# Rebalancing the fp16 high/low split of the normalised activations and the layer-1 gated products across Vector, Scalar and GpSimd

A Trainium2 kernel in raw Bass, reviewed for correctness before it was run.

## The reference

~~~python
import numpy as np
import jax
import jax.numpy as jnp
def _softmax(x, axis=-1):
    return jax.nn.softmax(x, axis=axis)
def _gelu(x):
    return jax.nn.gelu(x, approximate=True)
def _silu(x):
    return jax.nn.silu(x)
def _sigmoid(x):
    return jax.nn.sigmoid(x)
def _layernorm(x, axis=-1, eps=1e-05):
    m = jnp.mean(x, axis=axis, keepdims=True)
    v = jnp.var(x, axis=axis, keepdims=True)
    return (x - m) / jnp.sqrt(v + eps)
def _scatter_add(tgt, idx, src, axis=0):
    return tgt.at[idx].add(src)
def _segment_sum(src, seg, n):
    return jax.ops.segment_sum(src, seg, n)
kernel_name = 'mk_conv_preact_d2_conv_nhwc128_r2_2c2d84'
def setup_inputs(seed: int=0):
    np.random.seed(seed)
    _w = jnp.asarray
    def _rec_inputs():
        import jax
        import jax.numpy as jnp
        _gk = jax.random.key(seed)
        x = -0.000125 + 0.9999 * jax.random.normal(jax.random.fold_in(_gk, 1), (1, 256, 256, 64), jnp.float32)
        return x
    x = _rec_inputs()
    def _L0_conv_setup():
        import jax, jax.numpy as jnp
        import numpy as np
        EPS = 1e-05
        def _ln(x, w, b):
            mu = jnp.mean(x, axis=-1, keepdims=True)
            var = jnp.var(x, axis=-1, keepdims=True)
            return (x - mu) * jax.lax.rsqrt(var + EPS) * w + b
        key = jax.random.key(seed)
        ks = jax.random.split(key, 10)
        B, N, C_Z, C_H = (1, 256, 64, 64)
        s = 0.02
        return {'z': jax.random.normal(ks[0], (B, N, N, C_Z), dtype=jnp.float32), 'mask': jnp.ones((B, N, N), dtype=jnp.float32), 'ln_in_w': jnp.ones((C_Z,), jnp.float32), 'ln_in_b': jnp.zeros((C_Z,), jnp.float32), 'w_ap': jax.random.normal(ks[1], (C_Z, C_H), jnp.float32) * s, 'b_ap': jnp.zeros((C_H,), jnp.float32), 'w_ag': jax.random.normal(ks[2], (C_Z, C_H), jnp.float32) * s, 'b_ag': jnp.ones((C_H,), jnp.float32), 'w_bp': jax.random.normal(ks[3], (C_Z, C_H), jnp.float32) * s, 'b_bp': jnp.zeros((C_H,), jnp.float32), 'w_bg': jax.random.normal(ks[4], (C_Z, C_H), jnp.float32) * s, 'b_bg': jnp.ones((C_H,), jnp.float32), 'w_g': jax.random.normal(ks[5], (C_Z, C_Z), jnp.float32) * s, 'b_g': jnp.ones((C_Z,), jnp.float32), 'w_z': jax.random.normal(ks[6], (C_H, C_Z), jnp.float32) * s, 'b_z': jnp.zeros((C_Z,), jnp.float32), 'ln_out_w': jnp.ones((C_H,), jnp.float32), 'ln_out_b': jnp.zeros((C_H,), jnp.float32)}
    _L0_conv_all = _L0_conv_setup()
    _L0_conv_in = {k: v for k, v in _L0_conv_all.items() if k in ('mask', 'ln_in_w', 'ln_in_b', 'w_ap', 'b_ap', 'w_ag', 'b_ag', 'w_bp', 'b_bp', 'w_bg', 'b_bg', 'w_g', 'b_g', 'w_z', 'b_z', 'ln_out_w', 'ln_out_b')}
    del _L0_conv_all
    def _L1_conv_setup():
        import jax, jax.numpy as jnp
        import numpy as np
        EPS = 1e-05
        AXIS = 1
        def _sparse_norm(x, alpha, beta):
            m = jnp.mean(x)
            v = jnp.var(x)
            nv = jax.lax.stop_gradient((x - m) * jax.lax.rsqrt(v + EPS))
            return alpha * nv + beta
        def _lin(x, W, b):
            return jnp.einsum('bijc,oc->bijo', x, W) + b
        key = jax.random.key(seed)
        ks = jax.random.split(key, 8)
        L, Cin, Cd = (256, 64, 64)
        g = 1.0 / np.sqrt(2.0)
        std_proj = g * np.sqrt(2.0 / (Cin + Cd))
        std_gate = np.sqrt(2.0 / (Cin + Cd))
        def w(k, o, i, s):
            return (jax.random.normal(k, (o, i), jnp.float32) * s).astype(jnp.float32)
        return {'z': jax.random.normal(ks[0], (1, L, L, Cin), jnp.float32), 'alpha_in': jnp.ones((1,), jnp.float32), 'beta_in': jnp.zeros((1,), jnp.float32), 'W_la': w(ks[1], Cd, Cin, std_proj), 'b_la': jnp.zeros((Cd,), jnp.float32), 'W_ga': w(ks[2], Cd, Cin, std_gate), 'b_ga': jnp.zeros((Cd,), jnp.float32), 'W_lb': w(ks[3], Cd, Cin, std_proj), 'b_lb': jnp.zeros((Cd,), jnp.float32), 'W_gb': w(ks[4], Cd, Cin, std_gate), 'b_gb': jnp.zeros((Cd,), jnp.float32), 'alpha_o': jnp.ones((1,), jnp.float32), 'beta_o': jnp.zeros((1,), jnp.float32), 'W_go': w(ks[5], Cin, Cin, std_gate), 'b_go': jnp.zeros((Cin,), jnp.float32), 'W_lo': w(ks[6], Cin, Cd, std_proj), 'b_lo': jnp.zeros((Cin,), jnp.float32)}
    _L1_conv_all = _L1_conv_setup()
    _L1_conv_in = {k: v for k, v in _L1_conv_all.items() if k in ('alpha_in', 'beta_in', 'W_la', 'b_la', 'W_ga', 'b_ga', 'W_lb', 'b_lb', 'W_gb', 'b_gb', 'alpha_o', 'beta_o', 'W_go', 'b_go', 'W_lo', 'b_lo')}
    del _L1_conv_all
    return {'x': x, 'L0_conv_mask': _L0_conv_in['mask'], 'L0_conv_ln_in_w': _L0_conv_in['ln_in_w'], 'L0_conv_ln_in_b': _L0_conv_in['ln_in_b'], 'L0_conv_w_ap': _L0_conv_in['w_ap'], 'L0_conv_b_ap': _L0_conv_in['b_ap'], 'L0_conv_w_ag': _L0_conv_in['w_ag'], 'L0_conv_b_ag': _L0_conv_in['b_ag'], 'L0_conv_w_bp': _L0_conv_in['w_bp'], 'L0_conv_b_bp': _L0_conv_in['b_bp'], 'L0_conv_w_bg': _L0_conv_in['w_bg'], 'L0_conv_b_bg': _L0_conv_in['b_bg'], 'L0_conv_w_g': _L0_conv_in['w_g'], 'L0_conv_b_g': _L0_conv_in['b_g'], 'L0_conv_w_z': _L0_conv_in['w_z'], 'L0_conv_b_z': _L0_conv_in['b_z'], 'L0_conv_ln_out_w': _L0_conv_in['ln_out_w'], 'L0_conv_ln_out_b': _L0_conv_in['ln_out_b'], 'L1_conv_alpha_in': _L1_conv_in['alpha_in'], 'L1_conv_beta_in': _L1_conv_in['beta_in'], 'L1_conv_W_la': _L1_conv_in['W_la'], 'L1_conv_b_la': _L1_conv_in['b_la'], 'L1_conv_W_ga': _L1_conv_in['W_ga'], 'L1_conv_b_ga': _L1_conv_in['b_ga'], 'L1_conv_W_lb': _L1_conv_in['W_lb'], 'L1_conv_b_lb': _L1_conv_in['b_lb'], 'L1_conv_W_gb': _L1_conv_in['W_gb'], 'L1_conv_b_gb': _L1_conv_in['b_gb'], 'L1_conv_alpha_o': _L1_conv_in['alpha_o'], 'L1_conv_beta_o': _L1_conv_in['beta_o'], 'L1_conv_W_go': _L1_conv_in['W_go'], 'L1_conv_b_go': _L1_conv_in['b_go'], 'L1_conv_W_lo': _L1_conv_in['W_lo'], 'L1_conv_b_lo': _L1_conv_in['b_lo']}
def reference(x, L0_conv_mask, L0_conv_ln_in_w, L0_conv_ln_in_b, L0_conv_w_ap, L0_conv_b_ap, L0_conv_w_ag, L0_conv_b_ag, L0_conv_w_bp, L0_conv_b_bp, L0_conv_w_bg, L0_conv_b_bg, L0_conv_w_g, L0_conv_b_g, L0_conv_w_z, L0_conv_b_z, L0_conv_ln_out_w, L0_conv_ln_out_b, L1_conv_alpha_in, L1_conv_beta_in, L1_conv_W_la, L1_conv_b_la, L1_conv_W_ga, L1_conv_b_ga, L1_conv_W_lb, L1_conv_b_lb, L1_conv_W_gb, L1_conv_b_gb, L1_conv_alpha_o, L1_conv_beta_o, L1_conv_W_go, L1_conv_b_go, L1_conv_W_lo, L1_conv_b_lo):
    import jax
    import jax.numpy as jnp
    def _L0_conv_ref(z, mask, ln_in_w, ln_in_b, w_ap, b_ap, w_ag, b_ag, w_bp, b_bp, w_bg, b_bg, w_g, b_g, w_z, b_z, ln_out_w, ln_out_b):
        import jax, jax.numpy as jnp
        import numpy as np
        EPS = 1e-05
        def _ln(x, w, b):
            mu = jnp.mean(x, axis=-1, keepdims=True)
            var = jnp.var(x, axis=-1, keepdims=True)
            return (x - mu) * jax.lax.rsqrt(var + EPS) * w + b
        m = mask[..., None]
        zn = _ln(z, ln_in_w, ln_in_b)
        a = m * jax.nn.sigmoid(zn @ w_ag + b_ag) * (zn @ w_ap + b_ap)
        b = m * jax.nn.sigmoid(zn @ w_bg + b_bg) * (zn @ w_bp + b_bp)
        p = jnp.einsum('bikc,bjkc->bijc', a, b)
        x = _ln(p, ln_out_w, ln_out_b) @ w_z + b_z
        g = jax.nn.sigmoid(zn @ w_g + b_g)
        return x * g
    def _L1_conv_ref(z, alpha_in, beta_in, W_la, b_la, W_ga, b_ga, W_lb, b_lb, W_gb, b_gb, alpha_o, beta_o, W_go, b_go, W_lo, b_lo):
        import jax, jax.numpy as jnp
        import numpy as np
        EPS = 1e-05
        AXIS = 1
        def _sparse_norm(x, alpha, beta):
            m = jnp.mean(x)
            v = jnp.var(x)
            nv = jax.lax.stop_gradient((x - m) * jax.lax.rsqrt(v + EPS))
            return alpha * nv + beta
        def _lin(x, W, b):
            return jnp.einsum('bijc,oc->bijo', x, W) + b
        zn = _sparse_norm(z, alpha_in, beta_in)
        a = jax.nn.sigmoid(_lin(zn, W_ga, b_ga)) * _lin(zn, W_la, b_la)
        b = jax.nn.sigmoid(_lin(zn, W_gb, b_gb)) * _lin(zn, W_lb, b_lb)
        if AXIS == 1:
            k = jnp.einsum('bitc,bjtc->bijc', a, b)
        else:
            k = jnp.einsum('btic,btjc->bijc', a, b)
        kn = _sparse_norm(k, alpha_o, beta_o)
        return jax.nn.sigmoid(_lin(zn, W_go, b_go)) * _lin(kn, W_lo, b_lo)
    def _gn(v, G=32, eps=1e-05):
        B_, H_, W_, C_ = v.shape
        g = v.reshape(B_, H_, W_, G, C_ // G)
        m = jnp.mean(g, axis=(1, 2, 4), keepdims=True)
        s = jnp.var(g, axis=(1, 2, 4), keepdims=True)
        return ((g - m) / jnp.sqrt(s + eps)).reshape(v.shape)
    def _ln_c(v, eps=1e-06):
        m = jnp.mean(v, axis=-1, keepdims=True)
        s = jnp.var(v, axis=-1, keepdims=True)
        return (v - m) / jnp.sqrt(s + eps)
    def _ln_t(v, eps=1e-05):
        m = jnp.mean(v, axis=-1, keepdims=True)
        s = jnp.var(v, axis=-1, keepdims=True)
        return (v - m) / jnp.sqrt(s + eps)
    def _to_tokens(v):
        B_, H_, W_, C_ = v.shape
        return v.reshape(B_, H_ * W_, C_)
    def _from_tokens(t, like):
        return t.reshape(like.shape)
    x = x + _L0_conv_ref(_gn(x), L0_conv_mask, L0_conv_ln_in_w, L0_conv_ln_in_b, L0_conv_w_ap, L0_conv_b_ap, L0_conv_w_ag, L0_conv_b_ag, L0_conv_w_bp, L0_conv_b_bp, L0_conv_w_bg, L0_conv_b_bg, L0_conv_w_g, L0_conv_b_g, L0_conv_w_z, L0_conv_b_z, L0_conv_ln_out_w, L0_conv_ln_out_b)
    x = x + _L1_conv_ref(_gn(x), L1_conv_alpha_in, L1_conv_beta_in, L1_conv_W_la, L1_conv_b_la, L1_conv_W_ga, L1_conv_b_ga, L1_conv_W_lb, L1_conv_b_lb, L1_conv_W_gb, L1_conv_b_gb, L1_conv_alpha_o, L1_conv_beta_o, L1_conv_W_go, L1_conv_b_go, L1_conv_W_lo, L1_conv_b_lo)
    return x
_drawn_inputs = setup_inputs
def setup_inputs(seed=0):
    import zlib
    import numpy as np
    out = dict(_drawn_inputs(seed))
    spreads = {'L0_conv_ln_in_w': (1.0, 0.6),
     'L0_conv_ln_in_b': (0.0, 0.1),
     'L0_conv_b_ap': (0.0, 0.1),
     'L0_conv_b_ag': (1.0, 0.6),
     'L0_conv_b_bp': (0.0, 0.1),
     'L0_conv_b_bg': (1.0, 0.6),
     'L0_conv_b_g': (1.0, 0.6),
     'L0_conv_b_z': (0.0, 0.1),
     'L0_conv_ln_out_w': (1.0, 0.2),
     'L0_conv_ln_out_b': (0.0, 0.461),
     'L1_conv_b_la': (0.0, 0.1),
     'L1_conv_b_ga': (0.0, 0.671),
     'L1_conv_b_lb': (0.0, 0.1),
     'L1_conv_b_gb': (0.0, 0.54),
     'L1_conv_b_go': (0.0, 0.436),
     'L1_conv_b_lo': (0.0, 0.1)}
    factors = {'L0_conv_w_ag': 29.796, 'L0_conv_w_bg': 26.196, 'L0_conv_w_g': 8.0}
    for name, (base, spread) in spreads.items():
        noise = np.random.default_rng([zlib.crc32(name.encode()), seed]).standard_normal(out[name].shape)
        drawn = base * np.exp(spread * noise) if base else spread * noise
        out[name] = jnp.asarray(drawn.astype(out[name].dtype))
    for name, factor in factors.items():
        out[name] = (out[name] * factor).astype(out[name].dtype)
    return out
~~~

## The kernel before

This version passed the check below.

Parts that the change does not touch are left out, as marked.

~~~python
import numpy as np
from contextlib import ExitStack
import concourse.bass as bass
from concourse import mybir
ROWS = 256
COLS = 256
CH = 64
P = 128
ROW = 2 * CH
GR = 4
NG = ROWS // GR
BANK = 512
CHUNK = 16
NQ = CH // CHUNK
LOAD_ROWS = 16
LOAD_SLOTS = 4
LG = LOAD_ROWS // GR
BR = 32
BG = BR // GR
NB = ROWS // BR
HR = 16
HG = HR // GR
HS = 4
AHEAD = 4
SPREAD_LAG = 5
TG = 16
NT = NG // TG
QW = 4 * 2 * CHUNK
W_G = NQ * QW
W_Z = W_G + ROW
W_N = W_Z + ROW
EPS = 1e-5
Z_SCALE = 2.0 ** 8
W_TOP = 2.0 ** 13
SEL = 32 * 2 + 2 + 2 * (TG - 1) + 30
C_ID, C_GM, C_ONES, C_E0, C_NE0, C_N = 0, 128, 256, 384, 385, 386
L_CM, L_DROP, L_SEL, L_ECOL, L_BSEL, L_N = 0, 128, 256, 384, 512, 640
V_LNW, V_LNB, V_OW, V_OB, V_AI, V_BI, V_AO, V_BO, V_N = range(9)
def build(nc, x, mask, w0, w1, bias0, bias1, vecs, consts, norm_consts, spread, ones3, out):
# ... lines 40 to 42 left out
    ALU = mybir.AluOpType
    ACT = mybir.ActivationFunctionType
# ... lines 45 to 47 left out
    p_dram = nc.dram_tensor("p_scratch", [P, CH // 2, 2 * ROWS * 2], f32, kind="Internal").ap()
    p_blocks = p_dram.rearrange("p c (q r e) -> p (c q) (r e)", q=2, e=2)
    ctx = ExitStack()
    with ctx:
        def sb(name, cols, dt=f32):
            return ctx.enter_context(nc.sbuf_tensor(name, [P, cols], dt))
        def sem(name):
            return ctx.enter_context(nc.semaphore(name))
        XT_ALL = sb("XT_ALL", NG * BANK)
        XT = XT_ALL[:, :].rearrange("p (r n) -> p r n", n=P)
        halves = XT_ALL[:, :].bitcast(f16)
        AB = sb("AB", 2 * 2 * CHUNK * ROWS)
        CF = sb("CF", C_N)
        RAW = sb("RAW", W_N)
        EFF = sb("EFF", W_N)
        BROW = sb("BROW", ROW, bf16)
        ONES3 = sb("ONES3", P, bf16)
        MS = sb("MS", 2 * BANK)
        S1 = sb("S1", BANK)
        WK = sb("WK", 7 * BANK)
        REC = sb("REC", 6 * NG)
        rows_tmp = sb("rows_tmp", 2 * ROWS // 4)
        VEC = sb("VEC", V_N)
        T = sb("T", 24)
        PS = ctx.enter_context(nc.psum_tensor("PS", [P, 8, BANK], f32))
        w_hi, w_lo = (EFF[:, 0:W_Z].bitcast(f16)[:, i * W_Z:(i + 1) * W_Z] for i in range(2))
        def half(g, i):
            return halves[:, ds(g * (2 * BANK) + i * BANK, BANK)]
        ident = CF[:, C_ID:C_ID + P]
        group_mean = CF[:, C_GM:C_GM + P]
        ones = CF[:, C_ONES:C_ONES + P]
        bias_all = RAW[:, 0:W_Z]
        shift_all = EFF[:, W_Z:W_N]
        xs = AB[:, 0:LOAD_SLOTS * LOAD_ROWS * ROW].rearrange("p (s r m) -> p s r m", s=LOAD_SLOTS, m=ROW)
        at = LOAD_SLOTS * LOAD_ROWS * ROW
        def part(n):
            nonlocal at
            at += n
            return AB[:, at - n:at]
        zn = xs.rearrange("p s r m -> p (s r m)")[:, 0:4 * BANK].rearrange("p (s n) -> p s n", s=4)
        NCF = part(L_N)
        maskn = part(2 * COLS)
        brow0 = part(W_N)
        spread_sb = part(TG * P // 2).bitcast(bf16)
        sq = part(2 * BANK).rearrange("p (s n) -> p s n", s=2)
        ve, sd, rt, tmp = (part(BANK) for _ in range(4))
        parts3 = part(BANK // 2).bitcast(bf16)
        cs = part(P)
        wW = part(W_N)
        lnb_col = part(P)
        lnb_all = part(P)
        diag = part(P)
        assert at <= 2 * 2 * CHUNK * ROWS
        ab = AB[:, :].rearrange("p (q k r) -> p q k r", q=2, r=ROWS)
        ptb = AB[:, 0:2 * CH * BR * 2].rearrange("p (s m n) -> p s m n", s=2, n=2 * BR)
        xb = AB[:, 2 * CH * BR * 2:4 * CH * BR * 2].rearrange("p (s r m) -> p s r m", s=HS, m=ROW)
        sig = WK[:, 0:4 * 256].rearrange("p (s t k) -> p s t k", s=4, k=2 * CHUNK)
        st = WK[:, 1024:1024 + 4 * BANK].rearrange("p (s n e) -> p s n e", s=2, e=2)
        sqp = WK[:, 6 * BANK:7 * BANK]
        biased = [WK[:, 0:BANK], WK[:, BANK:2 * BANK], WK[:, 6 * BANK:7 * BANK], S1[:, :]]
        pn = WK[:, 0:2 * BANK].rearrange("p (s r m) -> p s r m", s=2, m=ROW)
# ... lines 109 to 125 left out
        mask_ready = sem("mask_ready")
        dve_step = sem("dve_step")
        dve_chain = sem("dve_chain")
        s1_done = sem("s1_done")
        small_in = sem("small_in")
        small_out = sem("small_out")
        var_ready = sem("var_ready")
        std_ready = sem("std_ready")
        norm_ready = sem("norm_ready")
        folded = sem("folded")
        hi_done = sem("hi_done")
        lo_done = sem("lo_done")
        biases_ready = sem("biases_ready")
        weights_ready = sem("weights_ready")
        mm1_done = sem("mm1_done")
        zc_done = sem("zc_done")
        sq_ready = sem("sq_ready")
        mm2_done = sem("mm2_done")
        rb_zero = sem("rb_zero")
        rb_ready = sem("rb_ready")
        bc_done = sem("bc_done")
        zn_done = sem("zn_done")
        proj_done = [sem(f"proj_done{layer}") for layer in range(2)]
        sig_done = sem("sig_done")
        msk_done = sem("msk_done")
        bias_added = sem("bias_added")
        gate_bias_added = sem("gate_bias_added")
        prod_done = [sem(f"prod_done{layer}") for layer in range(2)]
        ein_done = sem("ein_done")
        st_ready = sem("st_ready")
        sqp_ready = sem("sqp_ready")
        acc_done = sem("acc_done")
        p_stored = [sem(f"p_stored{s}") for s in range(2)]
        p_in = [sem(f"p_in{s}") for s in range(2)]
        xb_in = [sem(f"xb_in{s}") for s in range(HS)]
        xb_stored = [sem(f"xb_stored{s}") for s in range(HS)]
        pn_done = sem("pn_done")
        tb_done = sem("tb_done")
        pt_ready = sem("pt_ready")
# ... lines 165 to 169 left out
        x1tr_done = sem("x1tr_done")
        x1back_done = sem("x1back_done")
        x1t_ready = sem("x1t_ready")
        N_CONSTS = 6
        block = ctx.enter_context(nc.Block())
        def rounds(eng, body, n, peeled, last=None):
            for i in range(peeled):
                body(i)
            with eng.Fori(peeled, n if last is None else n - 1) as i:
                body(i)
            if last is not None:
                last(n - 1)
        def reached(eng, semaphore, value):
            if not isinstance(value, int) or value > 0:
                eng.wait_ge(semaphore, value)
        @block.sync
        def _(sp):
            def load_x(row, s):
                for h in range(2):
                    sp.dma_start(xs[:, s, h * LOAD_ROWS // 2:(h + 1) * LOAD_ROWS // 2, :],
                                 x_tok[:, ds(row + h * LOAD_ROWS // 2, LOAD_ROWS // 2), :]).then_inc(xs_in[s], 16)
            sp.dma_start(CF[:, :], consts).then_inc(ident_in, 16)
            load_x(0 * LOAD_ROWS, 0)
            load_x(1 * LOAD_ROWS, 1)
            sp.dma_start(maskn.rearrange("p (h c) -> p h c", h=2),
                         mask[0].rearrange("(h p) c -> p h c", h=2)).then_inc(mask_in, 16)
            load_x(2 * LOAD_ROWS, 2)
            load_x(3 * LOAD_ROWS, 3)
            with sp.Fori(1, ROWS // LOAD_ROWS // LOAD_SLOTS) as t4:
                for s in range(LOAD_SLOTS):
                    row = sp.snap(t4 * (LOAD_SLOTS * LOAD_ROWS) + s * LOAD_ROWS)
# ... lines 201 to 205 left out
            for layer in range(2):
# ... lines 207 to 222 left out
                def load_rows(row, s):
                    for h in range(2):
                        sp.dma_start(xb[:, s, h * HR // 2:(h + 1) * HR // 2, :],
                                     x_tok[:, ds(row + h * HR // 2, HR // 2), :]).then_inc(xb_in[s], 16)
                def store_rows(row, s):
                    sp.dma_start(out_tok[:, ds(row, HR), :], xb[:, s]).then_inc(xb_stored[s], 16)
                with sp.Fori(0, NQ - 1) as q:
                    for pair in range(CHUNK // 2):
# ... lines 231 to 278 left out
        def _(pe):
            def mm(dst, lhsT, rhs, start=True, stop=True):
                return nc.tensor.matmul(dst, lhsT, rhs, start=start, stop=stop)
            pe.wait_ge(ident_in, 16)
            def transpose_loads(t4):
                for s in range(LOAD_SLOTS):
                    for u in range(LG):
# ... lines 286 to 289 left out
                        for r in range(GR):
                            last = nc.tensor.transpose(PS[:, g % 4, r * P:(r + 1) * P], xs[:, s, u * GR + r, :], ident)
                        last.then_inc(tr_done, 1)
            transpose_loads(0)
            pe.wait_ge(mask_in, 16)
            for q in range(2):
                for h in range(2):
                    src = maskn.rearrange("p (h c q) -> p h q c", h=2, q=2)[:, h, q]
                    last = nc.tensor.transpose(PS[:, 7, (2 * q + h) * P:(2 * q + h + 1) * P], src, ident)
            last.then_inc(mask_tr, 1)
            with pe.Fori(1, ROWS // LOAD_ROWS // LOAD_SLOTS) as t4:
                transpose_loads(t4)
            smalls = [0]
            def small(pairs):
                smalls[0] += 1
                pe.wait_ge(small_in, smalls[0])
                for args in pairs:
                    last = mm(*args)
                last.then_inc(small_out, 1)
            pe.wait_ge(mask_ready, 1)
            small([(PS[:, 7, 0:1], group_mean, T[:, 0:1])])
# ... lines 311 to 330 left out
            def round_(t):
                spread = 0
                for u in range(TG + 1):
# ... lines 334 to 337 left out
                    if u >= 1:
                        v = u - 1
                        pe.wait_ge(sq_ready, t * TG + (v + 1))
                        if v == 0:
                            reached(pe, var_ready, t + 1)
                        s0 = L_SEL + 30 - 2 * v
                        mm(PS[0:96, 4, :], NCF[:, s0:s0 + 96], sq[:, v % 2], v == 0, v == TG - 1).then_inc(mm2_done, 1)
                    if isinstance(t, int) and t == 0:
                        if u == SPREAD_LAG:
# ... lines 347 to 355 left out
            for layer in range(2):
                free = sqp_ready if layer == 0 else st_ready
                def rows_times(bank, g, r, layer, column):
                    dst = bank[:, r * QW:(r + 1) * QW]
                    if layer == 1:
                        return mm(dst, XT[:, g * GR + r, :], EFF[:, ds(column, QW)])
                    hi, lo = (half(g, i)[:, r * P:(r + 1) * P] for i in range(2))
                    mm(dst, hi, w_hi[:, ds(column, QW)], True, False)
                    mm(dst, hi, w_lo[:, ds(column, QW)], False, False)
                    return mm(dst, lo, w_hi[:, ds(column, QW)], False, True)
                def project(q, g):
                    bank = PS[:, g % 4, :]
                    n = q * NG + (g - 3)
                    if layer == 0:
                        reached(pe, prod_done[0], n)
                    else:
                        reached(pe, bias_added, n)
                    for r in range(GR):
                        last = rows_times(bank, g, r, layer, q * QW)
                    last.then_inc(proj_done[layer], 1)
                def chunk(q):
                    for g in range(AHEAD, NG):
                        project(q, g)
                    for g in range(AHEAD):
                        project(q + 1, g)
                    pe.wait_ge(prod_done[layer], q * NG + NG)
                    for c in range(CHUNK):
                        reached(pe, free, q * CHUNK + (max(c - 3, 0) + CH * layer))
                        for jq in range(2):
                            for kq in range(2):
                                last = mm(PS[:, 4 + c % 4, jq * ROWS:(jq + 1) * ROWS],
                                          ab[:, kq, 2 * c + 1, jq::2], ab[:, kq, 2 * c, :], kq == 0, kq == 1)
                        last.then_inc(ein_done, 1)
                pe.wait_ge(folded, layer + 1)
                if layer == 0:
                    pe.wait_ge(lo_done, AHEAD)
                for g in range(AHEAD):
                    project(0, g)
                if layer == 0:
                    for u in range(TG):
                        spread_rstd(NT - 1, u)
                    pe.wait_ge(lo_done, NG)
                else:
                    pe.wait_ge(brow1_in, 16)
                    small([(PS[:, 5, :], shift_all, RAW[:, 0:BANK], True, False),
                           (PS[:, 5, :], ones[0:2, :], brow1[0:2, 0:BANK], False, True),
                           (PS[:, 6, 0:P], shift_all, RAW[:, W_G:W_Z], True, False),
                           (PS[:, 6, 0:P], ones[0:2, :], brow1[0:2, W_G:W_Z], False, True),
                           (PS[:, 6, P:2 * P], ones[0:2, :], brow1[0:2, W_Z:W_N])])
                    pe.wait_ge(biases_ready, 1)
                rounds(pe, chunk, NQ, 1 - layer)
                if layer == 1:
                    small([(PS[:, 7, 0:1], ones, T[:, 0:1])])
                    small([(PS[:, 7, 2:3], ones, T[:, 3:4])])
                w_out = (EFF if layer == 0 else RAW)[:, W_Z:W_N]
                base = NG * layer
                pe.wait_ge(free, CH * (layer + 1) if layer == 1 else CH)
                for step in range(NG + 3):
                    g = step
                    if g < NG:
                        pe.wait_ge(pn_done, base + g + 1)
                        reached(pe, pt_ready, base + g - 1)
                        for r in range(GR):
                            last = nc.tensor.transpose(PS[:, 4 + g % 2, r * P:(r + 1) * P], pn[:, g % 2, r, :], ident)
                        last.then_inc(tb_done, 1)
                    if AHEAD <= g < NG:
                        pe.wait_ge(sg_done if layer == 0 else gate_bias_added, g - 1)
                        for r in range(GR):
                            last = rows_times(PS[:, g % 2, :], g, r, layer, W_G)
                        last.then_inc(g_done, 1)
                    g = step - 1
                    if 0 <= g < NG:
# ... lines 428 to 431 left out
                        for r in range(GR):
                            last = mm(bank[:, r * P:(r + 1) * P], pt[:, g % 2, r * P:(r + 1) * P], w_out,
                                      False, r == GR - 1)
                        last.then_inc(z_done, 1)
                    g = step - 3
                    if layer == 0 and 0 <= g < NG:
# ... lines 438 to 441 left out
                        for r in range(GR):
                            row = g * GR + r
                            last = nc.tensor.transpose(PS[:, 2 + g % 2, r * P:(r + 1) * P],
                                                       xb[:, row // HR % HS, row % HR, :], ident)
                        last.then_inc(x1tr_done, 1)
                    g = step - 1
                    if layer == 1 and 0 <= g < NG:
# ... lines 449 to 452 left out
                        for r in range(GR):
                            last = nc.tensor.transpose(PS[:, 2 + g % 2, r * P:(r + 1) * P], XT[:, g * GR + r, :], ident)
                        last.then_inc(x1back_done, 1)
                if layer == 0:
                    pe.wait_ge(x1t_ready, NG)
# ... lines 458 to 461 left out
        def _(act):
            def transposed(t4):
                for g in range(LG * LOAD_SLOTS):
                    n = t4 * (LG * LOAD_SLOTS) + g
                    act.wait_ge(tr_done, n + 1)
                    nc.scalar.activation(XT[:, ds(n * GR, GR), :].rearrange("p r n -> p (r n)"), PS[:, g % 4, :],
                                         ACT.Copy).then_inc(xt_ready, 1)
            transposed(0)
            act.wait_ge(mask_tr, 1)
            nc.scalar.activation(maskT.rearrange("p q r -> p (q r)"), PS[:, 7, :], ACT.Copy).then_inc(mask_ready, 1)
            with act.Fori(1, ROWS // LOAD_ROWS // LOAD_SLOTS) as t4:
                transposed(t4)
            def root(n, dst, src):
                act.wait_ge(var_ready, n)
                nc.scalar.activation(dst, src, ACT.Sqrt).then_inc(std_ready, 1)
            root(1, T[:, 5:6], T[:, 4:5])
            act.wait_ge(norm_ready, 1)
            def centred(t):
                for u in range(TG):
                    n = t * TG + u
                    act.wait_ge(mm1_done, n + 1)
                    nc.scalar.activation(XT[:, ds(n * GR, GR), :].rearrange("p r n -> p (r n)"), PS[:, u % 4, :],
                                         ACT.Identity, bias=T[:, 15:16], scale=CF[:, C_NE0:C_NE0 + 1]
                                         ).then_inc(zc_done, 1)
                    reached(act, mm2_done, n - 1)
                    nc.scalar.activation(sq[:, u % 2], PS[:, u % 4, :], ACT.Square, bias=T[:, 14:15]
                                         ).then_inc(sq_ready, 1)
                root(t + 2, sd[0:96, :], ve[0:96, :])
            centred(0)
            with act.Fori(1, NT) as t:
                centred(t)
            for layer in range(2):
                base = NQ * NG * layer
                def gates(q, g4):
                    for u in range(4):
                        n = q * NG + (g4 * 4 + u)
                        if layer == 0:
                            act.wait_ge(proj_done[0], n + 1)
                            reached(act, prod_done[0], n - 3)
                            nc.scalar.activation(
                                sig[:, u], PS[:, u, :].rearrange("p (t k) -> p t k", k=4 * CHUNK)[:, :, 0:2 * CHUNK],
                                ACT.Sigmoid, scale=T[:, 22:23]).then_inc(sig_done, 1)
                        else:
                            act.wait_ge(bias_added, n + 1)
                            tile = biased[u].rearrange("p (t k) -> p t k", k=4 * CHUNK)[:, :, 0:2 * CHUNK]
                            nc.scalar.activation(tile, tile, ACT.Sigmoid).then_inc(sig_done, 1)
                def chunk(q, last=False):
                    with act.Fori(1, NG // 4) as g4:
                        gates(q, g4)
                    if not last:
                        gates(q + 1, 0)
                    for c in range(CHUNK):
                        s = (c // 2) % 2
                        act.wait_ge(ein_done, q * CHUNK + (c + 1 + CH * layer))
                        if c % 2 == 0:
                            reached(act, p_stored[s], q * (16 * CHUNK // 4) + 16 * (c // 4 + CH // 4 * layer))
                            reached(act, acc_done, q * CHUNK + (max(c - 2, 0) + CH * layer))
                        nc.scalar.activation(st[:, s, :, c % 2], PS[:, 4 + c % 4, :], ACT.Copy).then_inc(st_ready, 1)
                        if layer == 0:
                            reached(act, acc_done, q * CHUNK + c)
# ... lines 522 to 527 left out
                else:
                    root(NT + 5, T[:, 5:6], T[:, 4:5])
                act.wait_ge(weights_ready, layer + 1)
                for s in range(2):
                    act.wait_ge(p_stored[s], 16 * (CH // 4) * (layer + 1))
                def finish_steps(g0, n_steps, lo):
                    for k in range(n_steps):
                        g = g0 + k
                        if lo[0] <= k < lo[1]:
                            act.wait_ge(tb_done, g + (1 + base))
                            reached(act, z_done, g + (base - 1))
                            if layer == 1:
                                nc.scalar.activation(pt[:, k % 2], PS[:, 4 + k % 2, :], ACT.Identity,
                                                     bias=T[:, 8:9], scale=T[:, 6:7]).then_inc(pt_ready, 1)
                            else:
# ... lines 543 to 545 left out
                                if ahead:
                                    act.wait_ge(proj_done[0], NQ * NG + g + 1)
                                else:
                                    act.wait_ge(g_done, g - (AHEAD - 1))
                                reached(act, xadd_done, g - 3)
                                nc.scalar.activation(sg[k % 4], PS[:, k if ahead else k % 2, :], ACT.Sigmoid,
                                                     scale=T[:, 22:23]).then_inc(sg_done, 1)
                        if layer == 1 and lo[2] <= k < lo[3]:
                            act.wait_ge(gate_bias_added, g)
                            tile = sg[(k - 1) % 4]
                            nc.scalar.activation(tile, tile, ACT.Sigmoid).then_inc(sg_done, 1)
                        if layer == 0 and lo[2] <= k < lo[3]:
                            h = g - 4
                            act.wait_ge(x1tr_done, h + 1)
                            nc.scalar.activation(XT[:, ds(h * GR, GR), :].rearrange("p r n -> p (r n)"),
                                                 PS[:, 2 + k % 2, :], ACT.Copy).then_inc(x1t_ready, 1)
                first = 4 if layer == 0 else 1
                finish_steps(0, 16, (0, 16, first, 16))
                with act.Fori(1, NG // 16) as i:
                    finish_steps(i * 16, 16, (0, 16, 0, 16))
                finish_steps(NG, first, (0, 0, 0, first))
                if layer == 0:
                    root(NT + 3, T[:, 5:6], T[:, 4:5])
                    root(NT + 4, T[:, 17:18], T[:, 16:17])
        @block.gpsimd
        def _(pool):
            with pool.Fori(0, NG // 8) as t:
                for u in range(8):
                    n = t * 8 + u
                    pool.wait_ge(hi_done, n + 1)
                    nc.gpsimd.tensor_tensor(half(n, 1), zn[:, u % 4], half(n, 0), ALU.subtract).then_inc(lo_done, 1)
            with pool.Fori(0, NQ) as q:
                with pool.Fori(0, NG // 8) as g8:
                    for u in range(8):
                        pool.wait_ge(sig_done, q * NG + (g8 * 8 + (u + 1)))
                        rows = maskT[:, :, ds(g8 * (8 * GR) + u * GR, GR)].rearrange("p q r -> p r q")
                        tile = sig[:, u % 4].rearrange("p (r q) k -> p r q k", q=2)
                        nc.gpsimd.tensor_tensor(tile, tile, rows.unsqueeze(3).to_broadcast([P, GR, 2, 2 * CHUNK]),
                                                ALU.mult).then_inc(msk_done, 1)
            with pool.Fori(0, NB // 2) as b2:
                for s in range(HS):
                    pool.wait_ge(xb_in[s], b2 * 32 + 32)
                    for u in range(HG):
                        g = s * HG + u
                        pool.wait_ge(y_done, b2 * (2 * BG) + (g + 1))
                        rows = xb[:, s, u * GR:(u + 1) * GR, :].rearrange("p r m -> p (r m)")
                        nc.gpsimd.tensor_tensor(rows, rows, sg[g % 4], ALU.add).then_inc(xadd_done, 1)
            def products(q, g4):
                for u in range(4):
                    n = q * NG + (g4 * 4 + u)
                    pool.wait_ge(sig_done, n + (1 + NQ * NG))
                    v = biased[u].rearrange("p (r q k) -> p q k r", q=2, k=4 * CHUNK)
                    nc.gpsimd.tensor_tensor(ab[:, :, :, ds(g4 * (4 * GR) + u * GR, GR)], v[:, :, 2 * CHUNK:4 * CHUNK, :],
                                            v[:, :, 0:2 * CHUNK, :], ALU.mult).then_inc(prod_done[1], 1)
            with pool.Fori(0, NQ) as q:
                pool.wait_ge(ein_done, q * CHUNK + CH)
                products(q, 0)
                with pool.Fori(1, NG // 4) as g4:
                    products(q, g4)
        @block.vector
        def _(dve):
# ... lines 607 to 617 left out
            V = nc.vector
# ... lines 619 to 627 left out
            def group_norm(n):
# ... lines 629 to 633 left out
                answer()
                V.tensor_scalar(col(4), PS[:, 7, 2:3], EPS, None, ALU.add).then_inc(var_ready, 1)
                step(rsqrt(col(6), col(4), col(5), n, col(7)))
                step(V.scalar_tensor_tensor(col(8), col(2), -1.0, col(6), ALU.mult, ALU.mult))
# ... lines 638 to 659 left out
            dve.wait_ge(consts_in, 16 * N_CONSTS)
            V.tensor_scalar(cs, NCF[:, L_CM:L_CM + P], col(6), None, ALU.mult).then_inc(small_in, 1)
            answer()
            step(V.tensor_copy(col(14), PS[:, 7, 4:5]))
# ... lines 664 to 666 left out
            step(V.tensor_scalar(wW[:, W_Z:W_N], RAW[:, W_Z:W_N], VEC[:, V_OW:V_OW + 1], None, ALU.mult))
            step(V.tensor_scalar(lnb_col, NCF[:, L_ECOL:L_ECOL + P], VEC[:, V_LNB:V_LNB + 1], None, ALU.mult))
            V.tensor_scalar(lnb_all, ones, VEC[:, V_OB:V_OB + 1], None, ALU.mult).then_inc(small_in, 1)
            answer()
            w_all = wW[:, 0:W_Z]
            step(V.tensor_copy(wW[:, 0:BANK], PS[:, 5, :]))
            step(V.tensor_copy(wW[:, W_G:W_Z], PS[:, 6, 0:P]))
            step(V.tensor_copy(EFF[:, W_Z:W_N], PS[:, 6, P:2 * P]))
            step(V.tensor_reduce(col(20), w_all, mybir.AxisListType.X, ALU.max, apply_absolute_value=True))
            V.tensor_scalar(diag, ident, col(20), None, ALU.mult).then_inc(small_in, 1)
            answer()
            step(V.tensor_reduce(col(20), PS[:, 7, P:2 * P], mybir.AxisListType.X, ALU.max))
            step(V.tensor_scalar(col(20), col(20), 1e-30, None, ALU.max))
            step(V.reciprocal(col(21), col(20)))
            step(V.tensor_scalar(col(22), col(20), 1.0 / (W_TOP * Z_SCALE), None, ALU.mult))
            step(V.tensor_scalar(MS[:, 0:BANK], MS[:, 0:BANK], col(22), None, ALU.mult))
            step(V.tensor_scalar(w_all, w_all, col(21), W_TOP, ALU.mult, ALU.mult))
            step(V.tensor_copy(w_hi, w_all))
            step(V.tensor_tensor(w_lo, w_all, w_hi, ALU.subtract))
            split3(BROW[:, :], PS[:, 6, 2 * P:3 * P], lambda ins: final(ins, folded, 1))
            def normalise(t):
                dve.wait_ge(mm2_done, t * TG + TG)
                V.tensor_scalar(ve[0:96, :], PS[0:96, 4, :], EPS, None, ALU.add).then_inc(var_ready, 1)
                dve.wait_ge(std_ready, t + 2)
                r, w = rt[0:96, :], tmp[0:96, :]
                chain(t, V.reciprocal(r, sd[0:96, :]))
                chain(t, V.scalar_tensor_tensor(w, r, -0.5, r, ALU.mult, ALU.mult))
                chain(t, V.tensor_tensor(w, w, ve[0:96, :], ALU.mult))
                chain(t, V.scalar_tensor_tensor(r, w, 1.5, r, ALU.add, ALU.mult))
                reached(dve, bc_done, t * TG)
                chain(t, V.tensor_copy(parts3[0:96, :], r))
                chain(t, V.tensor_tensor(r[32:64, :], r[32:64, :], parts3[32:64, :], ALU.subtract))
                chain(t, V.tensor_tensor(r[64:96, :], r[64:96, :], parts3[64:96, :], ALU.subtract))
                chain(t, V.tensor_copy(parts3[32:64, :], r[32:64, :]))
                chain(t, V.tensor_copy(parts3[64:96, :], r[64:96, :]))
                chain(t, V.tensor_tensor(r[64:96, :], r[64:96, :], parts3[64:96, :], ALU.subtract))
                V.tensor_copy(parts3[64:96, :], r[64:96, :]).then_inc(rb_ready, 1)
                for u in range(TG):
                    n = t * TG + u
                    dve.wait_ge(bc_done, n + 1)
                    reached(dve, lo_done, n - 3)
                    V.tensor_tensor(zn[:, u % 4], XT[:, ds(n * GR, GR), :].rearrange("p r n -> p (r n)"),
                                    PS[:, 5 + u % 2, :], ALU.mult).then_inc(zn_done, 1)
                    if u > 0:
                        high(n - 1, (u - 1) % 4)
                high(t * TG + TG - 1, (TG - 1) % 4)
            def high(n, slot):
                dve.wait_ge(zn_done, n + 1)
                V.tensor_copy(half(n, 0), zn[:, slot]).then_inc(hi_done, 1)
            CHAIN = 10
            made = [0]
            def chain(t, ins):
                made[0] += 1
                ins.then_inc(dve_chain, 1)
                dve.wait_ge(dve_chain, t * CHAIN + made[0])
            def normalise_round(t):
                made[0] = 0
                normalise(t)
                assert made[0] == CHAIN
            rounds(dve, normalise_round, NT, 1)
            for layer in range(2):
                def products(q, g4):
                    for u in range(4):
                        n = q * NG + (g4 * 4 + u)
                        dve.wait_ge(msk_done, n + 1)
                        v = PS[:, u, :].rearrange("p (r q k) -> p q k r", q=2, k=4 * CHUNK)
                        w = sig[:, u].rearrange("p (r q) k -> p q k r", q=2)
                        V.tensor_tensor(ab[:, :, :, ds(g4 * (4 * GR) + u * GR, GR)], v[:, :, 2 * CHUNK:4 * CHUNK, :],
                                        w, ALU.mult).then_inc(prod_done[0], 1)
                def add_biases(q, g4):
                    for u in range(4):
                        n = q * NG + (g4 * 4 + u)
                        dve.wait_ge(proj_done[1], n + 1)
                        reached(dve, prod_done[1], n - 3)
                        bias = bias_all[:, ds(q * QW, QW)].unsqueeze(1).to_broadcast([P, GR, QW])
                        V.tensor_tensor(biased[u].rearrange("p (r m) -> p r m", m=QW),
                                        PS[:, u, :].rearrange("p (r m) -> p r m", m=QW), bias, ALU.add
                                        ).then_inc(bias_added, 1)
                def chunk(q, last=False):
                    if layer == 0:
                        with dve.Fori(0, NG // 4) as g4:
                            products(q, g4)
                    else:
                        with dve.Fori(1, NG // 4) as g4:
                            add_biases(q, g4)
                        if not last:
                            add_biases(q + 1, 0)
                    for c in range(CHUNK):
                        s = (c // 2) % 2
                        dve.wait_ge(st_ready, q * CHUNK + (c + 1 + CH * layer))
                        if layer == 0:
                            reached(dve, acc_done, q * CHUNK + c)
                            V.tensor_tensor(S1[:, :], S1[:, :], st[:, s, :, c % 2], ALU.add).then_inc(s1_done, 1)
                            dve.wait_ge(sqp_ready, q * CHUNK + (c + 1))
                            dve.wait_ge(s1_done, q * CHUNK + (c + 1))
                            V.tensor_tensor(S2, S2, sqp, ALU.add).then_inc(acc_done, 1)
                        else:
                            V.bn_stats(REC[:, ds((q * CHUNK + c) * 6, 6)], st[:, s, :, c % 2]).then_inc(acc_done, 1)
                if layer == 0:
                    rounds(dve, chunk, NQ, 1)
                else:
                    add_biases(0, 0)
                    rounds(dve, chunk, NQ, 0, lambda q: chunk(q, last=True))
                dve.wait_ge(acc_done, CH * (layer + 1))
                if layer == 0:
# ... lines 772 to 774 left out
                    V.tensor_scalar(var, var, 0.0, EPS, ALU.max, ALU.add).then_inc(var_ready, 1)
                    dve.wait_ge(std_ready, NT + 2)
                    def rstd_rows(i):
                        def rows(tile):
# ... lines 779 to 800 left out
                def finish_steps(g0, n_steps, lo):
                    for k in range(n_steps):
# ... lines 803 to 821 left out
                        if layer == 1 and lo[4] <= k < lo[5]:
# ... lines 823 to 826 left out
                            for h in gates:
                                ahead = isinstance(h, int) and h < AHEAD
                                place = h if ahead else (k - 1)
                                if ahead:
                                    dve.wait_ge(proj_done[1], NQ * NG + h + 1)
                                else:
                                    dve.wait_ge(g_done, h + (1 + NG - 2 * AHEAD))
# ... lines 834 to 862 left out
                if layer == 0:
# ... lines 864 to 880 left out
                    final(V.tensor_scalar(EFF[:, 0:W_Z], RAW[:, 0:W_Z], col(6), None, ALU.mult), folded, 2)
                    V.tensor_scalar(shift_all, ones, col(8), None, ALU.mult).then_inc(small_in, 1)
                    answer()
                    step(V.tensor_copy(bias_all[:, 0:BANK], PS[:, 5, :]))
# ... lines 885 to 915 left out
def kernel(**inputs):
# ... lines 917 to 955 left out
    args = [nc.dram_tensor(n, v.shape, mybir.dt.from_np(v.dtype), kind="ExternalInput").ap()
            for n, v in arrays.items()]
    out = nc.dram_tensor("out", (1, ROWS, COLS, CH), mybir.dt.float32, kind="ExternalOutput").ap()
# ... lines 959 to 962 left out
~~~

## The change

The change takes work off the busiest engine in two phases. The `zn` ring grows from four to eight slots. In the last normalisation round the Scalar engine makes the fp16 high halves, while GpSimd and Vector share the low halves through `LOWS_V`. In layer 1, GpSimd keeps three of every four gated products and Vector takes the fourth, one group late, inside `add_biases`. The new semaphores `lo_done_v` and `prod_done_v` count the work Vector takes over.

~~~diff
--- before.py
+++ after.py
@@ -83,9 +83,9 @@
         def part(n):
             nonlocal at
             at += n
             return AB[:, at - n:at]
-        zn = xs.rearrange("p s r m -> p (s r m)")[:, 0:4 * BANK].rearrange("p (s n) -> p s n", s=4)
+        zn = xs.rearrange("p s r m -> p (s r m)")[:, 0:8 * BANK].rearrange("p (s n) -> p s n", s=8)
         NCF = part(L_N)
         maskn = part(2 * COLS)
         brow0 = part(W_N)
         spread_sb = part(TG * P // 2).bitcast(bf16)
@@ -134,8 +134,9 @@
         norm_ready = sem("norm_ready")
         folded = sem("folded")
         hi_done = sem("hi_done")
         lo_done = sem("lo_done")
+        lo_done_v = sem("lo_done_v")
         biases_ready = sem("biases_ready")
         weights_ready = sem("weights_ready")
         mm1_done = sem("mm1_done")
         zc_done = sem("zc_done")
@@ -148,8 +149,9 @@
         proj_done = [sem(f"proj_done{layer}") for layer in range(2)]
         sig_done = sem("sig_done")
         msk_done = sem("msk_done")
         bias_added = sem("bias_added")
+        prod_done_v = sem("prod_done_v")
         gate_bias_added = sem("gate_bias_added")
         prod_done = [sem(f"prod_done{layer}") for layer in range(2)]
         ein_done = sem("ein_done")
         st_ready = sem("st_ready")
@@ -178,8 +180,11 @@
             with eng.Fori(peeled, n if last is None else n - 1) as i:
                 body(i)
             if last is not None:
                 last(n - 1)
+        LOWS_V = [u for u in range(TG) if u % 3 == 1]
+        def low_count(u):
+            return NG - TG + sum(v not in LOWS_V for v in range(u + 1))
         def reached(eng, semaphore, value):
             if not isinstance(value, int) or value > 0:
                 eng.wait_ge(semaphore, value)
         @block.sync
@@ -377,9 +382,13 @@
                     for g in range(AHEAD, NG):
                         project(q, g)
                     for g in range(AHEAD):
                         project(q + 1, g)
-                    pe.wait_ge(prod_done[layer], q * NG + NG)
+                    if layer == 0:
+                        pe.wait_ge(prod_done[0], q * NG + NG)
+                    else:
+                        pe.wait_ge(prod_done[1], q * (NG // 4 * 3) + NG // 4 * 3)
+                        pe.wait_ge(prod_done_v, q * (NG // 4) + NG // 4)
                     for c in range(CHUNK):
                         reached(pe, free, q * CHUNK + (max(c - 3, 0) + CH * layer))
                         for jq in range(2):
                             for kq in range(2):
@@ -393,9 +402,10 @@
                     project(0, g)
                 if layer == 0:
                     for u in range(TG):
                         spread_rstd(NT - 1, u)
-                    pe.wait_ge(lo_done, NG)
+                    pe.wait_ge(lo_done, low_count(TG - 1))
+                    pe.wait_ge(lo_done_v, len(LOWS_V))
                 else:
                     pe.wait_ge(brow1_in, 16)
                     small([(PS[:, 5, :], shift_all, RAW[:, 0:BANK], True, False),
                            (PS[:, 5, :], ones[0:2, :], brow1[0:2, 0:BANK], False, True),
@@ -489,8 +499,12 @@
                 root(t + 2, sd[0:96, :], ve[0:96, :])
             centred(0)
             with act.Fori(1, NT) as t:
                 centred(t)
+            for u in range(TG):
+                n = NG - TG + u
+                act.wait_ge(zn_done, n + 1)
+                nc.scalar.activation(half(n, 0), zn[:, u % 8], ACT.Copy).then_inc(hi_done, 1)
             for layer in range(2):
                 base = NQ * NG * layer
                 def gates(q, g4):
                     for u in range(4):
@@ -568,13 +582,17 @@
                     root(NT + 3, T[:, 5:6], T[:, 4:5])
                     root(NT + 4, T[:, 17:18], T[:, 16:17])
         @block.gpsimd
         def _(pool):
-            with pool.Fori(0, NG // 8) as t:
+            def low(n, u):
+                pool.wait_ge(hi_done, n + 1)
+                nc.gpsimd.tensor_tensor(half(n, 1), zn[:, u % 8], half(n, 0), ALU.subtract).then_inc(lo_done, 1)
+            with pool.Fori(0, (NG - TG) // 8) as t:
                 for u in range(8):
-                    n = t * 8 + u
-                    pool.wait_ge(hi_done, n + 1)
-                    nc.gpsimd.tensor_tensor(half(n, 1), zn[:, u % 4], half(n, 0), ALU.subtract).then_inc(lo_done, 1)
+                    low(t * 8 + u, u)
+            for u in range(TG):
+                if u not in LOWS_V:
+                    low(NG - TG + u, u)
             with pool.Fori(0, NQ) as q:
                 with pool.Fori(0, NG // 8) as g8:
                     for u in range(8):
                         pool.wait_ge(sig_done, q * NG + (g8 * 8 + (u + 1)))
@@ -590,9 +608,9 @@
                         pool.wait_ge(y_done, b2 * (2 * BG) + (g + 1))
                         rows = xb[:, s, u * GR:(u + 1) * GR, :].rearrange("p r m -> p (r m)")
                         nc.gpsimd.tensor_tensor(rows, rows, sg[g % 4], ALU.add).then_inc(xadd_done, 1)
             def products(q, g4):
-                for u in range(4):
+                for u in range(3):
                     n = q * NG + (g4 * 4 + u)
                     pool.wait_ge(sig_done, n + (1 + NQ * NG))
                     v = biased[u].rearrange("p (r q k) -> p q k r", q=2, k=4 * CHUNK)
                     nc.gpsimd.tensor_tensor(ab[:, :, :, ds(g4 * (4 * GR) + u * GR, GR)], v[:, :, 2 * CHUNK:4 * CHUNK, :],
@@ -683,9 +701,9 @@
             step(V.tensor_scalar(w_all, w_all, col(21), W_TOP, ALU.mult, ALU.mult))
             step(V.tensor_copy(w_hi, w_all))
             step(V.tensor_tensor(w_lo, w_all, w_hi, ALU.subtract))
             split3(BROW[:, :], PS[:, 6, 2 * P:3 * P], lambda ins: final(ins, folded, 1))
-            def normalise(t):
+            def normalise(t, last=False):
                 dve.wait_ge(mm2_done, t * TG + TG)
                 V.tensor_scalar(ve[0:96, :], PS[0:96, 4, :], EPS, None, ALU.add).then_inc(var_ready, 1)
                 dve.wait_ge(std_ready, t + 2)
                 r, w = rt[0:96, :], tmp[0:96, :]
@@ -703,14 +721,30 @@
                 V.tensor_copy(parts3[64:96, :], r[64:96, :]).then_inc(rb_ready, 1)
                 for u in range(TG):
                     n = t * TG + u
                     dve.wait_ge(bc_done, n + 1)
-                    reached(dve, lo_done, n - 3)
-                    V.tensor_tensor(zn[:, u % 4], XT[:, ds(n * GR, GR), :].rearrange("p r n -> p (r n)"),
+                    if last and u >= 8:
+                        if u - 8 in LOWS_V:
+                            dve.wait_ge(lo_done_v, LOWS_V.index(u - 8) + 1)
+                        else:
+                            dve.wait_ge(lo_done, low_count(u - 8))
+                    else:
+                        reached(dve, lo_done, n - 7)
+                    V.tensor_tensor(zn[:, u % 8], XT[:, ds(n * GR, GR), :].rearrange("p r n -> p (r n)"),
                                     PS[:, 5 + u % 2, :], ALU.mult).then_inc(zn_done, 1)
-                    if u > 0:
-                        high(n - 1, (u - 1) % 4)
-                high(t * TG + TG - 1, (TG - 1) % 4)
+                    if not last:
+                        if u > 0:
+                            high(n - 1, (u - 1) % 8)
+                    elif u - 2 in LOWS_V:
+                        low(u - 2)
+                if not last:
+                    high(t * TG + TG - 1, (TG - 1) % 8)
+                else:
+                    assert LOWS_V[-1] < TG - 2
+            def low(u):
+                n = NG - TG + u
+                dve.wait_ge(hi_done, n + 1)
+                V.tensor_tensor(half(n, 1), zn[:, u % 8], half(n, 0), ALU.subtract).then_inc(lo_done_v, 1)
             def high(n, slot):
                 dve.wait_ge(zn_done, n + 1)
                 V.tensor_copy(half(n, 0), zn[:, slot]).then_inc(hi_done, 1)
             CHAIN = 10
@@ -718,13 +752,13 @@
             def chain(t, ins):
                 made[0] += 1
                 ins.then_inc(dve_chain, 1)
                 dve.wait_ge(dve_chain, t * CHAIN + made[0])
-            def normalise_round(t):
+            def normalise_round(t, last=False):
                 made[0] = 0
-                normalise(t)
+                normalise(t, last)
                 assert made[0] == CHAIN
-            rounds(dve, normalise_round, NT, 1)
+            rounds(dve, normalise_round, NT, 1, lambda t: normalise_round(t, last=True))
             for layer in range(2):
                 def products(q, g4):
                     for u in range(4):
                         n = q * NG + (g4 * 4 + u)
@@ -732,13 +766,23 @@
                         v = PS[:, u, :].rearrange("p (r q k) -> p q k r", q=2, k=4 * CHUNK)
                         w = sig[:, u].rearrange("p (r q) k -> p q k r", q=2)
                         V.tensor_tensor(ab[:, :, :, ds(g4 * (4 * GR) + u * GR, GR)], v[:, :, 2 * CHUNK:4 * CHUNK, :],
                                         w, ALU.mult).then_inc(prod_done[0], 1)
-                def add_biases(q, g4):
+                def fourth_product(q, g4):
+                    dve.wait_ge(sig_done, q * NG + (g4 * 4 + (4 + NQ * NG)))
+                    v = biased[3].rearrange("p (r q k) -> p q k r", q=2, k=4 * CHUNK)
+                    V.tensor_tensor(ab[:, :, :, ds(g4 * (4 * GR) + 3 * GR, GR)], v[:, :, 2 * CHUNK:4 * CHUNK, :],
+                                    v[:, :, 0:2 * CHUNK, :], ALU.mult).then_inc(prod_done_v, 1)
+                def add_biases(q, g4, before=None):
                     for u in range(4):
                         n = q * NG + (g4 * 4 + u)
+                        if u == 1 and before is not None:
+                            fourth_product(*before)
                         dve.wait_ge(proj_done[1], n + 1)
-                        reached(dve, prod_done[1], n - 3)
+                        if u < 3:
+                            reached(dve, prod_done[1], q * (NG // 4 * 3) + (g4 * 3 + (u - 2)))
+                        else:
+                            reached(dve, prod_done_v, q * (NG // 4) + g4)
                         bias = bias_all[:, ds(q * QW, QW)].unsqueeze(1).to_broadcast([P, GR, QW])
                         V.tensor_tensor(biased[u].rearrange("p (r m) -> p r m", m=QW),
                                         PS[:, u, :].rearrange("p (r m) -> p r m", m=QW), bias, ALU.add
                                         ).then_inc(bias_added, 1)
@@ -747,11 +791,13 @@
                         with dve.Fori(0, NG // 4) as g4:
                             products(q, g4)
                     else:
                         with dve.Fori(1, NG // 4) as g4:
-                            add_biases(q, g4)
+                            add_biases(q, g4, (q, g4 - 1))
                         if not last:
-                            add_biases(q + 1, 0)
+                            add_biases(q + 1, 0, (q, NG // 4 - 1))
+                        else:
+                            fourth_product(q, NG // 4 - 1)
                     for c in range(CHUNK):
                         s = (c // 2) % 2
                         dve.wait_ge(st_ready, q * CHUNK + (c + 1 + CH * layer))
                         if layer == 0:
~~~

## The check

The check is the build for the chip, then a run in the instruction-level simulator with its race detector on. The run must end, and the outputs must be finite and agree with the reference within bounds. The ways it can end:

A. it passes
B. a data race: two accesses to the same memory (SBUF, PSUM or DRAM) that nothing orders, a PSUM bank conflict among them
C. a semaphore race: a wait that different increments can meet, or an increment or clear that is not ordered with a wait and can change what the wait sees
D. deadlock or hang: instructions wait on each other for ever, whether the build finds the cycle, the simulator stops, or the run times out
E. NaN or inf turns up in an output or on the way
F. wrong values: finite, but they differ from the reference by more than the check allows
G. a read of memory that was never written or still holds another tile's data, or an access out of bounds
H. the build refuses the kernel: no space, an operand or instruction that the hardware rules do not allow, or a check of the builder such as low-precision accumulation
I. the chip stops the program with an error

## The review, before the run

**zn ring.** Eight slots are 4096 columns, inside the 8192 of `xs`, so they stay below the first `part`. PE has transposed every load before `mm2_done` can release the first `zn` write. In rounds 0 to 2, `reached(dve, lo_done, n - 7)` is the count for occupant n-8, and TG is a multiple of 8, so `u % 8` equals `n % 8`.

**Last round.** `rounds` runs t=0, then a loop over 1 and 2, then t=3 with `last=True`. `LOWS_V` is 1, 4, 7, 10, 13. GpSimd makes 48 + 11 = 59 increments, which equals `low_count(15)`. At u=8 Vector needs `lo_done` 49, at u=9 `lo_done_v` 1 (issued at u=3), at u=12 2 (u=6), and at u=15 3 (u=9). Every low waits for `hi_done`, so Scalar's read of the slot is covered too.

Scalar's copies come after all of `centred` and need only `zn_done`, so no cycle forms. They overwrite XT only after `zn_done` shows that Vector has read it. PE waits for 59 and 5 before `project(0, 4)`. Its first four groups need only `lo_done` 4, all from GpSimd.

**hi_done has two producers.** Vector makes 48 increments, then Scalar makes 16. Scalar's first waits for `zn_done` 49, from a Vector instruction issued after `high(47)`. The handover is ordered provided Vector increments land in program order.

**zn against ab.** `ab` overlays the ring. For slots read by GpSimd, low(63) precedes the masks in GpSimd's program order, and Vector waits for `msk_done`. The earlier version already relied on this. Scalar's reads precede its own `gates`.

Vector's `low(13)` is weaker. It reads slot 5, columns 2560–3071, after the last `zn_done`. `products(0, 0)` then writes k=10 and 11 of `ab` there, and Vector never waits for `lo_done_v` 5. PE's wait for it comes only after the first four projections. What remains is a write after a read on one in-order engine, with the `msk_done` wait between them. The Trainium skill's VectorE page warns of stale same-engine reads after writes; this is the opposite hazard. This place deserves the least trust.

**Layer-1 counts.** GpSimd makes 48 products per q and Vector 16; PE waits for `q*48+48` and `q*16+16`. For u<3, `g4*3 + (u - 2)` is exactly product (g4-1, u). For u=3, `q*16 + g4` is the fourth product of g4-1. For (q+1, 0) the values become q*48+46+u and q*16+16, also right. The first call gives -2, -1, 0 and 0, which `reached` skips. The final `fourth_product(3, 15)` waits for `sig_done` 512, the total.

**Layer-1 cycles.** `fourth_product` needs the sigmoid of the previous group, whose bias Vector has already added. PE's `project(q + 1, 0..3)` needs at most `bias_added` (q+1)*64, delivered before Vector reaches `add_biases(q + 1, 0)`. No wait depends on itself.

**ab in layer 1.** Vector writes rows g4*16+12 to +15 and GpSimd the other twelve, so the writes are disjoint. Interleaved strided access by two engines already existed in `st`. GpSimd waits for `ein_done` before each chunk. Vector has no such line, but it has passed `st_ready` for c=15 of the previous chunk, which Scalar raises after `ein_done`. For q=0 its `sig_done` 260 lies behind everything that released GpSimd's first product at 257.

**biased[3].** Bias write, Scalar sigmoid, Vector product and rewrite are linked by `bias_added`, `sig_done` and `prod_done_v`.

**Operands and numerics.** Vector already subtracts fp16 from fp32 into fp16 for `w_lo`, and the 4-D product shape is that of the layer-0 `products`. A Scalar Copy into fp16 changes at most the rounding of the high half, which the low half absorbs. Nothing unwritten is read.

Chances: A 68%, B 14%, C 7%, D 5%, E 1%, F 2%, G 1%, H 1%, I 1%.
Forecast: A

## The result

The version failed with a data race.

~~~text
RaceCondition: Single-core race (core 0)
WRITE(AB) without proper synchronization with prior op READ(AB) which is DVE instruction #270, but this WRITE is only synchronized with DVE instructions through #269.
Prior Instruction I-10839 : DVE TensorTensor wait:S[hi_done]>=62 out=[dt.float16@XT_ALL_set+62976:[[65536, 128], [1, 512]]] in=[dt.float32@AB_set+2560:[[16384, 128], [1, 512]], dt.float16@XT_ALL_set+62464:[[65536, 128], [1, 512]]] op=AluOpType.subtract  update:S[lo_done_v]++1
Current Instruction I-10850 : DVE TensorTensor out=[dt.float32@AB_set:R[DVE_tmp_10855][[16384, 128], [256, 64], [1, 4]]] in=[dt.float32@PS_set+32:[[4096, 128], [64, 2], [1, 32], [128, 4]], dt.float32@WK_set:[[3584, 128], [1, 64], [64, 4]]] op=AluOpType.mult  update:S[prod_done0]++1
~~~

## The repair

A later version passed the same check. Against the failing version:

~~~diff
--- before.py
+++ after.py
@@ -803,18 +803,20 @@
                         if layer == 0:
                             reached(dve, acc_done, q * CHUNK + c)
                             V.tensor_tensor(S1[:, :], S1[:, :], st[:, s, :, c % 2], ALU.add).then_inc(s1_done, 1)
                             dve.wait_ge(sqp_ready, q * CHUNK + (c + 1))
                             dve.wait_ge(s1_done, q * CHUNK + (c + 1))
                             V.tensor_tensor(S2, S2, sqp, ALU.add).then_inc(acc_done, 1)
                         else:
                             V.bn_stats(REC[:, ds((q * CHUNK + c) * 6, 6)], st[:, s, :, c % 2]).then_inc(acc_done, 1)
                 if layer == 0:
+                    dve.wait_ge(lo_done, low_count(TG - 1))
+                    dve.wait_ge(lo_done_v, len(LOWS_V))
                     rounds(dve, chunk, NQ, 1)
                 else:
                     add_biases(0, 0)
                     rounds(dve, chunk, NQ, 0, lambda q: chunk(q, last=True))
                 dve.wait_ge(acc_done, CH * (layer + 1))
                 if layer == 0:
                     var = sqp
                     step(V.scalar_tensor_tensor(S1[:, :], S1[:, :], 1.0 / CH ** 2, S1[:, :], ALU.mult, ALU.mult))
                     step(V.scalar_tensor_tensor(var, S2, 1.0 / CH, S1[:, :], ALU.mult, ALU.subtract))
~~~

## Why

**The two accesses.** The prior instruction is Vector's `low(13)`. Its wait `hi_done>=62` gives n = 61, so u = 61 - 48 = 13. Its output offset 62976 is 61 × 1024 + 512, which is `half(61, 1)`. Its input `AB_set+2560` is 5 × 512, slot 13 % 8 = 5 of `zn`.

The current instruction is a layer-0 product. It reads PSUM at column 32 of bank 0 and `WK_set` at column 0, so u = 0. It writes four columns at every step of 256 across `ab`. At k = 10 that starts at column 2560 plus the group's offset, inside the slot that `low(13)` reads.

**What orders them.** `low(13)` runs at u = 15, under `elif u - 2 in LOWS_V`, after the `zn` write of group 63. It is the last Vector instruction of the round. Its completion raises only `lo_done_v`, to 5.

The product waits only on `dve.wait_ge(msk_done, n + 1)`. Trace that back. GpSimd masks after its own lows and after `sig_done`. Scalar's sigmoid comes after its sixteen copies, and the last copy waits for `zn_done` 64. That increment comes from the `zn` write of group 63, the Vector instruction just before `low(13)` in code order. This matches the tool: synchronised through #269, while the read is #270.

No step of that chain waits for `lo_done_v` 5. PE has such a wait, `pe.wait_ge(lo_done_v, len(LOWS_V))`, but it comes after `project(0, 0)` to `project(0, 3)`. Those four projections feed the trip q = 0, g4 = 0. From n = 4 on, `proj_done` lies behind PE's wait, so only that first trip is exposed. The printed address is a register, but this count leaves no other trip.

**Why it is new.** Before the change, all lows ran on GpSimd. There the masks follow the lows in the same queue, and `msk_done` carried that order to Vector. Moving some lows to Vector gave `ab`'s old storage a reader outside that chain. The other Vector lows escape the message because they come before #269. Vector also waits for the first three itself, at u = 9, 12 and 15.

**The repair.** `dve.wait_ge(lo_done_v, len(LOWS_V))` before `rounds(dve, chunk, NQ, 1)` removes the race. All five increments come from Vector instructions already issued, and the fifth is raised by `low(13)`. No product can be issued until that read has completed. This is a real ordering, not a silenced check. It cannot deadlock: `low(13)` needs `hi_done` 62 from Scalar, and Scalar's copies need only `zn_done`.

The added `dve.wait_ge(lo_done, low_count(TG - 1))` concerns GpSimd's lows. The message does not name them, and the earlier version passed with that order carried by `msk_done` alone. By this reading it plays no part in removing the reported race. The second wait without the first is not run.

**Not settled.** The detector stopped at this pair, so the failing run says nothing about later parts. The repaired version's pass does cover them: the layer-1 split is unchanged by the repair, as are the two producers of `hi_done`.

## On a chip

Nothing shown establishes harm on a chip. The two instructions run in order on one engine, and the later one starts only after a `msk_done` wait that needs Scalar's last copy, a sigmoid and a mask, so `low(13)` has very probably finished reading by then. The Trainium skill's page "VectorE: DVE Perf Modes" reports stale same-engine reads after a write with no semaphore between them, but no measurement of a write overtaking an earlier instruction's read.

## The review in hindsight

The review found the exact pair: `low(13)`, slot 5, columns 2560–3071, `products(0, 0)`, and no Vector wait for `lo_done_v` 5 before it. It called this the place deserving least trust.

It nevertheless discounted the suspicion with "What remains is a write after a read on one in-order engine, with the `msk_done` wait between them". That leans, without a line of code behind it, on one engine's program order counting as synchronisation for the detector. The `msk_done` wait was also given weight although, by the review's own account, nothing in its chain waits for `low(13)`.

The change itself showed the rule. `dve.wait_ge(lo_done_v, LOWS_V.index(u - 8) + 1)` makes Vector wait for its own earlier read before it overwrites a `zn` slot. `reached(dve, prod_done_v, q * (NG // 4) + g4)` does the same for `biased[3]`. Both are same-engine writes after reads, guarded by a semaphore. The overwrite of the ring by `ab` is the same hazard without the guard. The distinction between the two hazards bears on the chip, not on this check; with it set aside, the finding pointed to B, well above 14%.

## What to carry to other kernels

When work moves from one engine to another, list every buffer that work reads and find who next overwrites the storage, including overlays under another name. The old order may have come from the former engine's queue and does not move with the work.

In this run the detector did not take program order on Vector as ordering a write after an earlier read. Where no explicit drain stands between the two, follow the writer's waits back and check that they reach the compute reader's own completion increment, or that of a later compute instruction on the reader's engine, not just the instruction before it. Give special care to the last occupants of a ring, since the ring's own reuse waits do not wait for them.
